# A change to a kernel

A Trainium2 kernel in raw Bass. Each change is traced through the code before it is run; then its result is given, and at the end why.

## The inputs

From the reference program:

~~~python
kernel_name = 'mk_seq_postln_d1_jaxref_r8_557d6e'
~~~

The reference program's inputs, by name, type and shape:

~~~text
L0_attn_x: float32 [8, 512, 128]
L0_attn_Wq: float32 [128, 128]
L0_attn_Wk: float32 [128, 64]
L0_attn_Wv: float32 [128, 64]
L0_attn_Wo: float32 [128, 128]
L0_attn_lambda_q1: float32 [4]
L0_attn_lambda_k1: float32 [4]
L0_attn_lambda_q2: float32 [4]
L0_attn_lambda_k2: float32 [4]
L0_attn_rms_w: float32 [8]
L0_ffn_router_w: float32 [128, 8]
L0_ffn_router_b: float32 [8]
L0_ffn_w1: float32 [8, 128, 1024]
L0_ffn_w2: float32 [8, 512, 128]
~~~

## The kernel

This version passes the check below. Parts that the changes do not touch are left out, as marked.

~~~python
import math
from contextlib import ExitStack
import numpy as np
import concourse.bass as bass
from concourse import mybir
F32 = mybir.dt.float32
BF16 = mybir.dt.bfloat16
U32 = mybir.dt.uint32
I32 = mybir.dt.int32
ALU = mybir.AluOpType
ACT = mybir.ActivationFunctionType
AX = mybir.AxisListType
B, T, E = 8, 512, 128
P = 128
H, KVH = 16, 8
HD = E // H // 2
NI = T // P
NX = 8
FFN = 512
NF = FFN // P
LAMBDA_INIT = 0.8 - 0.6 * math.exp(-0.3 * 12)
RMS_EPS, LN_EPS = 1e-6, 1e-5
MASKED = -1e30
BIG = 3e38
MINUS_ONES = float(np.uint32(0xBF80BF80).view(np.float32))
Q_PART = [0, 0, 0, 1, 1, 2]
K_PART = [0, 1, 2, 0, 1, 0]
TERMS = len(Q_PART)
L = 64
NB = T // L
KROWS = TERMS * HD
MAXROWS = 3
VW = 2 * HD + 1
SUPER = KVH // 2
NS = B * SUPER
CH = [0, 8, 1, 7, 2, 6, 3, 5, 4]
NC = len(CH)
NU = 2 * NC
LAG = 2
PHASES = NS + LAG
STEPS = [(0, 1), (2, 3), (3, 2), (4, 5), (5, 4), (6, 7), (7, 6), (8, 8)]
PIECES = [(0, 0, 256), (0, 256, T), (2, 448, T), (1, 64, 288), (1, 288, T), (4, 384, T), (3, 128, T), (5, 192, T),
          (6, 320, T), (7, 256, T)]
PV_AT = {3: [0], 5: [1, 2], 6: [3], 7: [4, 5], 8: [6]}
PV_TAIL_AT = {0: [7], 1: [8, 9]}
NPV = len(PIECES)
WARM_WAIT = 46
WARM = [[3, 3, 0, 3, 3, 3, 3, 3, 5], [3, 3, 0, 3, 3, 3, 3, 3, 3], [3, 3, 1]]
NEWTON = 15
FLOOR = 2 * HD * RMS_EPS
SLOT = 256
NSLOT = B * T // SLOT + NX - 1
NTILE = B * T // P
PAD = T + SLOT
REGION = B * T + PAD
GROUP_BATCH = [B - 3, B - 2, B - 1]
FULL = [-((NX * (SLOT - 1) - T * (b + 1)) // SLOT) for b in GROUP_BATCH[:2]]
COUNT = [FULL[0], FULL[1] - FULL[0], NSLOT - FULL[1]]
FIRST = [0, FULL[0], FULL[1]]
BLOCKS = B * T // P + NX - 1 - 2 * FULL[1]
SHORT = 2 * COUNT[2] - BLOCKS
PAIRS = COUNT[2] - SHORT
ORDER = list(range(COUNT[2]))
COLUMN = list(range(FIRST[2])) + [FIRST[2] + i for i in ORDER]
WIDE = [2] * FIRST[2] + [2 if i < PAIRS else 1 for i in ORDER]
def before(j, steps):
    return sum(steps(i) for i in range(j))
def ln_before(j):
    return before(j, lambda i: 2 + 3 * WIDE[i])
def norm_before(j):
    return before(j, lambda i: WIDE[i])
def roots_before(j):
    return before(j, lambda i: 1 + WIDE[i])
def outs_before(j, par):
    return before(j, lambda i: 16 * WIDE[i] if i % 2 == par else 0)
SORTED_ROWS = NX * REGION + PAD
RING = 4
WRING = 10
LAST = NSLOT - 2
XW = E + 2
PAIR_USES = [(2, "turn_max", 1), (4, "turn_ot", 3)]
BATCH_USES = [(2, "q", -4), (2, "k", -3), (2, "v", -2)]
FOR_DVE = ("wo", "router", "rank")
CHAIN = {"turn_attn": (8, 6), "wo": (9, 6), "norm": (10, 1), "turn_x1": (10, 6), "router": (11, 2),
         "chances": (11, 6), "rank": (12, 1), "sort": (12, 3)}
CHAIN_SHORT = {"turn_attn": (8, 2), "wo": (8, 4), "norm": (8, 5), "turn_x1": (9, 1), "router": (9, 3),
               "chances": (9, 4), "rank": (9, 6), "sort": (9, 7)}
CHAIN_USES = ["turn_attn", "wo", "turn_x1", "router", "rank"]
TAIL = [("turn_ot", NS - 1)] + [(name, B - 1) for name in CHAIN_USES]
TAIL_NO = {use: n for n, use in enumerate(TAIL)}
CHAIN_GROUP = {**CHAIN, "rank": (12, 2), "sort": (12, 6)}
JOBS = {"guess": (7, 8, 3), "stats": (9, 14, 6), "choose": (11, 6, 8), "chance": (12, 0, 2),
        "place": (12, 4, 3)}
JOBS_SHORT = {"stats": (8, 9), "choose": (9, 7), "chance": (9, 12), "place": (9, 13)}
def jobs_at(g, u):
    for b in range(B - 1):
        for name, (lag, first, steps) in JOBS.items():
            if b == B - 3 and name == "place":
                first = 8
            if b == B - 2 and name in JOBS_SHORT:
                lag, first = JOBS_SHORT[name]
                if (SUPER * b + lag, first) == (g, u):
                    for k in range(steps):
                        yield name, b, k
            else:
                k = (g - SUPER * b - lag) * NU + u - first
                if 0 <= k < steps:
                    yield name, b, k
def chain_at(name, g, t):
    for b in range(B - 1):
        lag, slot = {B - 3: CHAIN_GROUP, B - 2: CHAIN_SHORT}.get(b, CHAIN)[name]
        if (SUPER * b + lag, slot) == (g, t):
            return b
    return None
def uses(g, t):
    found = []
    for slot, name, lag in PAIR_USES:
        if slot == t and 0 <= g - lag < NS and (name, g - lag) not in TAIL_NO:
            found.append((name, g - lag))
    for slot, name, lag in BATCH_USES:
# ... lines 121 to 128 left out
def rings():
    nat, st, nat_out, st_out = {}, {}, 0, 0
    nat_at, st_at = [], []
    for g in range(PHASES):
        for t in range(NC):
            if g < NS:
                for u in (2 * t, 2 * t + 1):
                    nat["max", g, u] = len(nat_at)
                    nat_out += 1
                    nat_at.append(nat_out)
            if 0 <= g - LAG < NS:
                for u in (2 * t, 2 * t + 1):
                    st["exp", g - LAG, u] = len(st_at)
# ... lines 142 to 153 left out
NAT_NO, ST_NO, NAT_OUT, ST_OUT = rings()
NAT_RING, ST_RING = 3, 4
def build(nc, xT, x, wq, wv, wo, lam, rms, router_w, router_b, w12, c_rope, c_sign, c_ident, c_mask, c_tri, c_iota,
          c_rows, c_pad, out):
    with ExitStack() as ctx:
        def sb(name, shape, dt=F32):
            return ctx.enter_context(nc.sbuf_tensor(name, shape, dt))
        def bank(name, width=512):
            return ctx.enter_context(nc.psum_tensor(name, [P, width], F32))
        def sem(name):
            return ctx.enter_context(nc.semaphore(name))
        qk_parts = nc.dram_tensor("qk_parts", (B, 2, TERMS, HD // 2, 2, SUPER * 2, 4, T), BF16).ap()
        max_rows = nc.dram_tensor("max_rows", (NS, 2, 3, 2, 2, NB, L), BF16).ap()
        x_sorted = nc.dram_tensor("x_sorted", (SORTED_ROWS, XW), F32).ap()
# ... lines 168 to 183 left out
        lam_d = sb("lam_d", [P, 4])
# ... lines 185 to 191 left out
        xr = sb("xr", [P, 4, T])
        rot = sb("rot", [P, 2, T])
# ... lines 194 to 230 left out
        BT = [P, NI, NX]
        logit = sb("logit", BT)
        less = sb("less", BT)
        chance = sb("chance", BT)
        coded = sb("coded", BT)
        chosen = sb("chosen", [P, 2, NI, NX], BF16)
# ... lines 237 to 244 left out
        NG = max(COUNT)
# ... lines 246 to 265 left out
        NL = COUNT[2]
# ... lines 267 to 282 left out
        XS = RING * SLOT // P * XW
        wbuf = sb("wbuf", [P, RING, 3 * FFN])
        xr_flat = xr[:, :, :].rearrange("p i t -> p (i t)")
        xs = xr_flat[:, 0:XS].rearrange("p (n a d) -> p n a d", n=RING, a=SLOT // P)
        xst = xr_flat[:, XS:XS + 2 * SLOT].rearrange("p (n t) -> p n t", n=2)
# ... lines 288 to 307 left out
        s_const = sem("s_const")
        s_kminus = sem("s_kminus")
        s_xt = sem("s_xt")
        s_xn = sem("s_xn")
        s_half = sem("s_half")
        s_mzero = sem("s_mzero")
        s_vzero = sem("s_vzero")
        s_lam = sem("s_lam")
        s_lexp = sem("s_lexp")
        s_won = sem("s_won")
        s_first = sem("s_first")
        s_xr = sem("s_xr")
        s_swap = sem("s_swap")
        s_rot = sem("s_rot")
        s_split = [sem("s_split_q"), sem("s_split_k")]
        s_written = [sem("s_written_q"), sem("s_written_k")]
        s_vaug = sem("s_vaug")
        s_qd = [sem(f"s_qd{i}") for i in range(SUPER)]
        s_kd = [sem(f"s_kd{i}") for i in range(SUPER)]
        s_nat = sem("s_nat")
        s_nfree = sem("s_nfree")
        s_mt = sem("s_mt")
        s_msp = sem("s_msp")
        s_mw = sem("s_mw")
        s_mrow = [sem(f"s_mrow{i}") for i in range(SUPER)]
# ... lines 333 to 374 left out
        RT_STEPS = 12
        def wait(eng, s, n):
            if not isinstance(n, int) or n > 0:
                eng.wait_ge(s, n)
        def nat_wait(eng, no):
            if no >= NAT_RING:
                eng.wait_ge(s_nfree, NAT_OUT[no - NAT_RING])
        def st_wait(eng, no):
            if no >= ST_RING:
                eng.wait_ge(s_sfree, ST_OUT[no - ST_RING])
        def place(name, n):
            if (name, n) in TAIL_NO:
                return pv_b, s_tail, TAIL_NO[name, n], s_tfree
            if name in FOR_DVE:
                return nat_b[NAT_NO[name, n] % NAT_RING], s_nat, NAT_NO[name, n], s_nfree
            return st_b[ST_NO[name, n] % ST_RING], s_st, ST_NO[name, n], s_sfree
        def emptied(eng, name, n):
            if (name, n) in TAIL_NO:
                eng.wait_ge(s_tfree, TAIL_NO[name, n] + 1)
            elif name in FOR_DVE:
                eng.wait_ge(s_nfree, NAT_OUT[NAT_NO[name, n]])
            else:
                eng.wait_ge(s_sfree, ST_OUT[ST_NO[name, n]])
        def batch_of(g, lag):
            b = (g - lag) // SUPER
            return b if (g - lag) % SUPER == 0 and 0 <= b < B else None
        def over(a, shape, axis):
            return a.unsqueeze(axis).to_broadcast(shape)
# ... lines 403 to 414 left out
        ALL_CONST = 16 * len(consts)
        TERMS_OF = [sorted(enumerate(parts_of), key=lambda of: of[1]) for parts_of in (Q_PART, K_PART)]
        PART_DONE = [1, 3, 4]
        ROPE_ORDER, ROPE_BANK = [0, 2, 1, 3], [2, 3, 5, 6, 7, 4]
        def rotated(bn, a):
            return 6 * (bn - 1) + 3 * a
        def write_part(eng, bn, a, only, done=None):
            wait(eng, s_split[a], 4 * bn + PART_DONE[only])
            for term, part in TERMS_OF[a]:
                if part == only:
                    eng.dma_start(qk_parts[bn, a, term].rearrange("d f x w t -> (d f x w) t"),
                                  parts[:, a, part, :]).then_inc(done or s_written[a], 16)
        def write_parts(eng, bn, a):
            for part in range(len(PART_DONE)):
                write_part(eng, bn, a, part)
        def group_of(s, r):
            return L * (s % SUPER // 2) + L // 2 * r
        def load_rows(eng, dst, s, a, done):
            for r in range(2):
                lo = group_of(s, r)
                eng.dma_start(dst[lo:lo + KROWS, s % 2].rearrange("p v j t -> p (v j t)"),
                              qk_parts[s // SUPER, a, :, :, :, 2 * (s % SUPER) + r].rearrange("m d f w t -> (m d f) (w t)"))\
                    .then_inc(done, 16)
        STORED = 16 * TERMS
        EARLY = 16 * K_PART.count(0)
        def written(a, batches):
            return STORED * batches - (EARLY if a and batches else 0)
        LOADED = 16 * 2
        MAXED = 16 * 2
        @block.sync
        def _(sp):
            def max_out(s):
                wait(sp, s_sfree, ST_OUT[ST_NO["turn_max", s]])
                for j in range(2):
                    sp.dma_start(max_rows[s, :, :, :, j].rearrange("r k v q l -> (r k v) q l"),
                                 mturn[:, L * j:L * j + L]).then_inc(s_mw, 16)
            def max_in(s):
                wait(sp, s_mw, 32 * (s + 1))
                for r in range(2):
                    lo = group_of(s, r) + KROWS
                    sp.dma_start(qd[lo:lo + MAXROWS, s % 2].rearrange("p v j t -> p (v j t)"),
                                 max_rows[s, r].rearrange("k v j q l -> k (v j q l)")).then_inc(s_mrow[s % SUPER], 16)
            sp.dma_start(xt_s[:, :], xT[:, 0]).then_inc(s_xt, 16)
            def swap(bn, a):
                wait(sp, s_sfree, ST_OUT[ST_NO["qk"[a], bn]])
                for half in range(2):
                    lo, other = P // 2 * half, P // 2 * (1 - half)
                    sp.dma_start(xr[lo:lo + P // 2, 2 * a + 1, :], rot[other:other + P // 2, a, :]).then_inc(s_swap, 16)
            def operands(s):
                b, q = s // SUPER, s % SUPER
                if s >= SUPER:
                    wait(sp, s_st, ST_NO["exp", s - SUPER, NU - 1] + 1)
                for a, dst, done in ((1, kd, s_kd), (0, qd, s_qd)):
                    if s or a:
                        wait(sp, s_written[a], written(a, b + 1))
                        load_rows(sp, dst, s, a, done[q])
            sp.dma_start(bits[:, :, :], c_mask).then_inc(s_bits, 16)
            write_parts(sp, 0, 0)
            write_part(sp, 0, 1, 2)
            sp.wait_ge(s_kminus, 1)
            sp.wait_ge(s_early, EARLY)
            operands(0)
            sp.wait_ge(s_first, 3)
            sp.dma_start(xt_s[:, :], xT[:, 1]).then_inc(s_xt, 16)
            for g in range(PHASES):
                if g == 2:
                    sp.dma_start(x_sorted[NX * REGION:SORTED_ROWS, :], c_pad).then_inc(s_spare, 16)
                if g + 1 < NS:
                    operands(g + 1)
                if 0 <= g - 1 < NS:
                    max_out(g - 1)
                for a in range(2):
                    if batch_of(g, a - 4):
                        swap(batch_of(g, a - 4), a)
                if 0 <= g - 1 < NS:
                    max_in(g - 1)
                for a in range(2):
                    if batch_of(g, a - 3):
                        write_parts(sp, batch_of(g, a - 3), a)
                b = batch_of(g, -2)
                if b and b + 1 < B:
                    wait(sp, s_sfree, ST_OUT[ST_NO["v", b]])
                    sp.dma_start(xt_s[:, :], xT[:, b + 1]).then_inc(s_xt, 16)
                for b in range(B - 1):
                    if g == SUPER * b + (CHAIN_SHORT if b == B - 2 else CHAIN)["wo"][0] + 1:
                        emptied(sp, "wo", b)
                        sp.dma_start(xn[:, :, :], x[(b + 1) * T:(b + 2) * T, :].rearrange("(i p) d -> p i d", p=P))\
                            .then_inc(s_xn, 16)
            def weights(j):
                if j in FIRST:
                    sp.wait_ge(s_es, FIRST.index(j) + 1)
                if j == RING:
                    sp.wait_ge(s_pv, NPV * NS)
                wait(sp, s_y, j - WRING + 1)
                c = COLUMN[j]
                row = sp.value_load(es_i[0:1, c:c + 1], min_val=0, max_val=(NX - 1) * P)
                sp.dma_start(w_slots[j % WRING], w12[bass.ds(row, P), :]).then_inc(s_wg[j % WRING], 16)
            AHEAD = {RING: list(range(RING, FIRST[2])), FIRST[2]: [FIRST[2]]}
# ... lines 513 to 545 left out
        def _(pe):
            def nat_bank(s, u):
                return nat_b[NAT_NO["max", s, u] % NAT_RING]
            def st_bank(s, u):
                return st_b[ST_NO["exp", s, u] % ST_RING]
            def mask(bk, lo, h, wide, table, first, step, cols, start):
                for c in range(2):
                    pe.matmul(bk[L * c:L * c + L, :].rearrange("p (n t) -> p n t", t=L)[:, first:first + step * (wide - 1) + 1:step, cols],
                              unit_h[lo:lo + L // 2, h, :], table[lo:lo + L // 2, h, 0:wide, cols],
                              start=start, stop=True, skip_group_check=not start)
            def nat_mask(s, u):
                i = CH[u // 2]
                bk, lo = nat_bank(s, u), group_of(s, u % 2)
                first, step, wide = (NB - 1 - i, i, 2) if 0 < i < NB else (NB - 1, 1, 1)
                mask(bk, lo, 0, wide, mask_h, first, step, slice(0, L), True)
                mask(bk, lo, 1, wide, mask_h, first, step, slice(L // 2, L), False)
            def nat_part(s, u, second):
                i = CH[u // 2]
                bk, lo, wa = nat_bank(s, u), group_of(s, u % 2), L * (NB - i)
                n, cols, keys = (i - 1, slice(wa, T), T - wa) if second else (NB - 1 - i, slice(0, wa), wa)
                for c in range(2):
                    m = pe.matmul(bk[L * c:L * c + L, cols], qd[lo:lo + KROWS, s % 2, second, c, L * n:L * n + L],
                                  kd[lo:lo + KROWS, s % 2, second, c, 0:keys],
                                  start=False, stop=True, skip_group_check=True)
                return m
            def st_mask(s, u):
                i = CH[u // 2]
                bk, lo = st_bank(s, u), group_of(s, 1 - u % 2)
                step, wide = (NB - i, 2) if 0 < i < NB else (NB, 1)
                mask(bk, lo, 1, wide, turned_h, 0, step, slice(0, L), True)
                mask(bk, lo, 0, wide, turned_h, 0, step, slice(0, L // 2), False)
            def st_part(s, u, second):
                i = CH[u // 2]
                bk, lo, wa = st_bank(s, u), group_of(s, 1 - u % 2), L * (NB - i)
                n, cols, queries = (NB - i, slice(wa, T), slice(wa, T)) if second else (i, slice(0, wa), slice(L * i, T))
                for c in range(2):
                    m = pe.matmul(bk[L * c:L * c + L, cols],
                                  kd[lo:lo + KROWS + MAXROWS, s % 2, second, c, L * n:L * n + L],
                                  qd[lo:lo + KROWS + MAXROWS, s % 2, second, c, queries],
                                  start=False, stop=True, skip_group_check=True)
                return m
# ... lines 587 to 630 left out
            def project_first(a, bk):
                wait(pe, s_xr, 2)
                for c in range(4):
                    lo, f = 32 * c, c % 2
                    pe.matmul(bk[lo:lo + 32, :], wq_s[:, 2 * a, lo:lo + 32], xr[:, 2 * f, :], start=True, stop=False)
                wait(pe, s_xr, 4)
                wait(pe, s_sign, 16 + a + 1)
                for c in range(4):
                    lo, f = 32 * c, c % 2
                    m = pe.matmul(bk[lo:lo + 32, :], wq_s[:, 2 * a + 1, lo:lo + 32], xr[:, 2 * f + 1, :], start=False,
                                  stop=True)
                return m
            def project_v(bk):
                for i in range(NI):
                    m = pe.matmul(bk[:, L * i:L * i + L], xt_s[:, i * P:(i + 1) * P], wv_s[:, :], start=True, stop=True)
                return m
# ... lines 647 to 703 left out
            def warm(n):
                for _ in range(n):
                    pe.matmul(pv_b[:, :], ident_b, bits[:, 2:6, :].rearrange("p h t -> p (h t)"), start=True, stop=True)
# ... lines 707 to 735 left out
            def turn_x(j):
                k, n = j // RING, j % RING
                if j == 0:
                    wait(pe, s_sfree, ST_OUT[-1])
                wait(pe, s_xs[n], 16 * (k + 1))
                wait(pe, s_xst, j)
                for a in range(WIDE[j]):
                    m = pe.transpose(banks[4][:, a * P:(a + 1) * P], xs[:, n, a, 0:E], ident[:, :])
                m.then_inc(s_xturn, 1)
# ... lines 745 to 759 left out
            def down(j):
                n = j % RING
                wait(pe, s_u, NF * (j + 1))
                if j >= 2:
                    wait(pe, s_ln, ln_before(j - 2) + 1 + WIDE[j - 2])
                for a in range(WIDE[j]):
                    for f in range(NF):
                        m = pe.matmul(banks[5 + n % 2][:, a * P:(a + 1) * P],
                                      u_s[:, n % 2, f, a * P:(a + 1) * P],
                                      w_slots[j % WRING][:, 2 * FFN + f * P:2 * FFN + (f + 1) * P],
                                      start=f == 0, stop=f == NF - 1)
                m.then_inc(s_y, 1)
# ... lines 772 to 805 left out
        def _(act):
# ... lines 807 to 810 left out
            def exp(s, u):
                pos, r = u // 2, 1 - u % 2
                no = ST_NO["exp", s, u]
                wait(act, s_st, no + 1)
                if s:
                    piece = max(n for n in range(NPV) if pos in STEPS[PIECES[n][0]])
                    wait(act, s_pv, NPV * (s - 1) + piece + 1)
                nc.scalar.activation(prob[:, pos, r, :], st_b[no % ST_RING][:, :], ACT.Exp,
                                     scale=HD ** -0.5).then_inc(s_sfree, 1)
            def take_v(src, bn, done):
                for j in range(2):
                    for h in range(2):
                        nc.scalar.activation(v_aug[L * j:L * j + L, bn % 2, :, h:NB:2, VW * j:VW * j + 2 * HD],
                                             src[L * h:L * h + L, 0:NI * L]
                                             .rearrange("p (i k v) -> p k i v", k=KVH, v=2 * HD),
                                             ACT.Copy).then_inc(done, 1)
            def take(name, n):
                if name in FOR_DVE:
                    return
                bk, done, no, free = place(name, n)
                wait(act, done, no + 1)
                if name == "v":
                    wait(act, s_pv, NPV * SUPER * (n - 1))
                    take_v(bk, n, s_sfree)
                    return
                if name == "turn_max":
                    wait(act, s_mw, 32 * n)
                    dst, src = mturn[:, :], bk[0:96, 0:P // 2].bitcast(BF16)
                elif name == "turn_ot":
                    q = n % SUPER
                    if q == 0 and n:
                        wait(act, s_post, 4 * (n // SUPER - 1) + 1)
                    dst = on_s[:, :, 2 * q:2 * q + 2, :, :].rearrange("p i k r c -> p i (k r) c")
                    src = bk[:, :].rearrange("p (i t c) -> p i t c", i=NI, t=4)[:, :, :, 0:2 * VW]
                elif name == "turn_attn":
                    if n:
                        emptied(act, "wo", n - 1)
                    dst, src = dt_s[:, :], bk[:, :]
                elif name in "qk":
                    a = "qk".index(name)
                    wait(act, s_split[a], 4 * n)
                    dst, src = rot[:, a, :], bk[:, :]
                else:
                    if n:
                        emptied(act, "router", n - 1)
                    dst, src = x1t[:, :], bk[:, :]
                nc.scalar.activation(dst, src, ACT.Copy).then_inc(free, 1)
            def chances(b):
                wait(act, s_rt, RT_STEPS * b + 2)
                wait(act, s_rt, RT_STEPS * (b - 1) + 9)
                nc.scalar.activation(chance[:, :, :].rearrange("p i e -> p (i e)"),
                                     less[:, :, :].rearrange("p i e -> p (i e)"), ACT.Exp).then_inc(s_rexp, 1)
            def take_ot(s):
                wait(act, s_pv, NPV * (s + 1))
                nc.scalar.activation(ot[:, :], pv_b[:, :], ACT.Copy).then_inc(s_ot, 1)
            def part(a, k):
                if k == 0:
                    wait(act, s_first, a + 1)
                wait(act, s_split[a], 2 * k)
                nc.scalar.activation(parts[:, a, k, :], (banks[a][:, :], rest[:, a, :])[k], ACT.Copy)\
                    .then_inc(s_split[a], 1)
            for i in range(2):
                wait(act, s_spread, 4 + i + 1)
                nc.scalar.activation(rope[:, i, :], banks[ROPE_BANK[4 + i]][:, :], ACT.Copy).then_inc(s_rows, 1)
            for a in range(2):
                for k in range(2):
                    part(a, k)
            write_part(act, 0, 1, 1)
            act.wait_ge(s_first, 3)
            act.wait_ge(s_vzero, 3)
            take_v(banks[4], 0, s_vaug)
            wait(act, s_written[0], STORED)
            load_rows(act, qd, 0, 0, s_qd[0])
            act.wait_ge(s_qd[0], LOADED)
            for dst, src in consts:
                nc.scalar.dma_start(dst, src).then_inc(s_const, 16)
            nc.scalar.dma_start(xn[:, :, :], x[0:T, :].rearrange("(i p) d -> p i d", p=P)).then_inc(s_xn, 16)
            act.wait_ge(s_lam, 2)
            nc.scalar.activation(lam_d[:, 2:4], lam_d[:, 0:2], ACT.Exp).then_inc(s_lexp, 1)
            for g in range(PHASES):
                for t in range(NC):
                    if t == 2 and 0 <= g - LAG - 1 < NS:
                        take_ot(g - LAG - 1)
                    if 0 <= g - LAG < NS:
                        exp(g - LAG, 2 * t)
                        exp(g - LAG, 2 * t + 1)
                    for name, n in uses(g, t):
                        take(name, n)
                    b = chain_at("chances", g, t)
                    if b is not None:
                        chances(b)
            def normalise(j):
                n = j % RING
                wait(act, s_rs2, roots_before(j + 1))
                wait(act, s_outs[n % 2], outs_before(j, j % 2))
                for a in range(WIDE[j]):
                    nc.scalar.activation(ynorm[:, n % 2, a, :], ymix[:, n % 2, a, :], ACT.Identity,
                                         bias=shift2[:, n % 2, a:a + 1],
                                         scale=rstd2[:, n % 2, a:a + 1]).then_inc(s_norm, 1)
            def take_x(j):
                wait(act, s_xturn, j + 1)
                wait(act, s_h, NF * (j - 1))
                nc.scalar.copy(xst[:, j % 2, 0:P * WIDE[j]], banks[4][:, 0:P * WIDE[j]]).then_inc(s_xst, 1)
            def silu(j):
                for f in range(NF):
                    if (j, f) == (3, 2):
                        normalise(0)
                    if (j, f) == (3, NF - 1):
                        chances(B - 1)
                    wait(act, s_h, NF * j + f + 1)
                    wait(act, s_u, NF * (j - 1) + f + 1)
                    nc.scalar.activation(sa[:, f, 0:P * WIDE[j]], banks[f][:, 0:P * WIDE[j]], ACT.Silu).then_inc(s_silu, 1)
            take_ot(NS - 1)
            take("turn_ot", NS - 1)
            silu(0)
            take_x(1)
# ... lines 927 to 947 left out
        def _(pool):
            pool.memset(half[:, :], -0.5).then_inc(s_half, 1)
            pool.memset(kd[:, :, :, :, :].rearrange("p n v j t -> p (n v j t)").bitcast(F32), MINUS_ONES)\
                .then_inc(s_kminus, 1)
            pool.memset(v_aug[:, :, :, :, :].rearrange("p b k n v -> p (b k n v)"), 0.0).then_inc(s_vzero, 1)
            for j in range(2):
                pool.wait_ge(s_vzero, j + 1)
                pool.memset(v_aug[L * j:L * j + L, :, :, :, VW * j + 2 * HD:VW * j + VW]
                            .rearrange("p b k n v -> p (b k n) v"), 1.0).then_inc(s_vzero, 1)
            def rotate(bn, a):
                n = rotated(bn, a)
                wait(pool, s_sfree, ST_OUT[ST_NO["qk"[a], bn]])
                nc.gpsimd.tensor_tensor(xr[:, 2 * a, :], rot[:, a, :], rope[:, 0, :], ALU.mult).then_inc(s_rot, 1)
                wait(pool, s_swap, 32 * (2 * (bn - 1) + a + 1))
                nc.gpsimd.tensor_tensor(xr[:, 2 * a + 1, :], xr[:, 2 * a + 1, :], rope[:, 1, :], ALU.mult).then_inc(s_rot, 1)
                wait(pool, s_rot, n + 2)
                nc.gpsimd.tensor_tensor(rot[:, a, :], xr[:, 2 * a, :], xr[:, 2 * a + 1, :], ALU.add).then_inc(s_rot, 1)
            def split(bn, a, k):
                wait(pool, s_split[a], 4 * bn + k)
                if k == 0:
                    wait(pool, s_rot, rotated(bn, a) + 3)
                if k != 1:
                    wait(pool, s_written[a], written(a, bn))
                if a and k == 0 and bn == 1:
                    pool.wait_ge(s_early, EARLY)
                if k == 0:
                    m = nc.gpsimd.tensor_copy(parts[:, a, 0, :], rot[:, a, :])
                elif k == 1:
                    m = nc.gpsimd.tensor_tensor(rest[:, a, :], rot[:, a, :], parts[:, a, 0, :], ALU.subtract)
                elif k == 2:
                    m = nc.gpsimd.tensor_copy(parts[:, a, 1, :], rest[:, a, :])
# ... lines 979 to 981 left out
            def split_max(s):
# ... lines 983 to 985 left out
                if s:
                    wait(pool, s_sfree, ST_OUT[ST_NO["turn_max", s - 1]])
                nc.gpsimd.tensor_copy(msplit[:, :, 0, :], src).then_inc(s_msp, 1)
                wait(pool, s_msp, n + 1)
# ... lines 990 to 995 left out
            NH = NI * KVH * 2
            values = on_s[:, :, :, :, :].rearrange("p i k r (j v) -> p (i k r) j v", v=VW)
            heads = at[:, :, :].rearrange("p (n j) v -> p n j v", j=2)
            def over_total(b):
                emptied(pool, "turn_ot", SUPER * b + SUPER - 1)
                if b == 0:
                    pool.wait_ge(s_lam, 3)
                wait(pool, s_post, 4 * b)
                nc.gpsimd.tensor_scalar(low[:, :], values[:, :, 0, 2 * HD], lam_n[:, 0:1], None, ALU.mult)\
# ... lines 1005 to 1013 left out
            def difference(b):
                wait(pool, s_post, 4 * b + 1)
                wait(pool, s_low, 2 * b + 2)
                nc.gpsimd.tensor_tensor(dif[:, :, :], heads[:, :, 0, :], heads[:, :, 1, :], ALU.add).then_inc(s_post, 1)
                wait(pool, s_floor, 3 * b + 1)
                nc.gpsimd.tensor_tensor(floor[:, :], both[:, :], both[:, :], ALU.mult).then_inc(s_floor, 1)
                wait(pool, s_floor, 3 * b + 2)
                nc.gpsimd.tensor_scalar(floor[:, :], floor[:, :], FLOOR, None, ALU.mult).then_inc(s_floor, 1)
# ... lines 1022 to 1034 left out
            def inverse_root(b):
                n = NEWTON * b
                for k in range(3):
                    m = n + 3 + 4 * k
                    wait(pool, s_newton, m)
                    nc.gpsimd.tensor_tensor(ny[:, :], rinv[:, :], rinv[:, :], ALU.mult).then_inc(s_newton, 1)
                    wait(pool, s_newton, m + 1)
                    nc.gpsimd.tensor_tensor(ny[:, :], ny[:, :], nv[:, :], ALU.mult).then_inc(s_newton, 1)
                    wait(pool, s_newton, m + 2)
                    nc.gpsimd.tensor_scalar(ny[:, :], ny[:, :], 1.5, None, ALU.add).then_inc(s_newton, 1)
                    wait(pool, s_newton, m + 3)
                    nc.gpsimd.tensor_tensor(rinv[:, :], rinv[:, :], ny[:, :], ALU.mult).then_inc(s_newton, 1)
            def rms_norm(b):
                wait(pool, s_newton, NEWTON * (b + 1))
                wait(pool, s_post, 4 * b + 3)
                if b:
                    wait(pool, s_sfree, ST_OUT[ST_NO["turn_attn", b - 1]])
                nc.gpsimd.tensor_tensor(dn[:, :, :], dif[:, :, :],
                                        rinv[:, :].unsqueeze(2).to_broadcast([P, NH, 2 * HD]), ALU.mult)\
                    .then_inc(s_post, 1)
# ... lines 1055 to 1067 left out
            def sort(b):
                wait(pool, s_x1, NI * (b + 1))
                pool.wait_ge(s_zero, 3)
                wait(pool, s_rt, RT_STEPS * b + 10)
                wait(pool, s_pos, b + 1)
                if b == B - 1:
                    wait(pool, s_padded, 16 * NX)
                for n in range(NI * b, NI * b + NI):
                    nc.gpsimd.indirect_dma_start(out=x_sorted,
                                                 out_offset=bass.IndirectOffsetOnAxis(pos_u[:, n:n + 1], 0),
                                                 in_=x1_all[:, n, :], in_offset=None)\
                        .then_inc(s_scat[max(0, b - GROUP_BATCH[0])], 16)
# ... lines 1080 to 1115 left out
            def scatter(j):
                if j < LAST:
                    pool.wait_ge(s_norm, norm_before(j + 1))
                else:
                    pool.wait_ge(s_last, j - LAST + 1)
                for a in range(WIDE[j]):
                    nc.gpsimd.indirect_dma_start(out=out, out_offset=bass.IndirectOffsetOnAxis(row_u[:, j, a:a + 1], 0),
                                                 in_=ynorm[:, j % 2, a, :], in_offset=None)\
                        .then_inc(s_outs[j % 2], 16)
            def spread(j):
                par, w = j % 2, WIDE[j]
                pool.wait_ge(s_ln, ln_before(j + 1))
                wait(pool, s_norm, norm_before(j - 1))
                nc.gpsimd.tensor_tensor(rstd2[:, par, 0:w], var2[:, par, 0:w], half[:, 0:w], ALU.pow).then_inc(s_rs2, 1)
                if j >= LAST:
                    return
                pool.wait_ge(s_rs2, roots_before(j) + 1)
                for a in range(w):
                    nc.gpsimd.tensor_scalar(shift2[:, par, a:a + 1], bag2[:, par, a, 0:1], rstd2[:, par, a:a + 1],
                                            -1.0, ALU.mult, ALU.mult).then_inc(s_rs2, 1)
# ... lines 1136 to 1154 left out
        def _(dve):
            V = nc.vector
# ... lines 1157 to 1160 left out
            def first_rest(a, k):
                wait(dve, s_split[a], 2 * k + 1)
                src, dst = ((banks[a][:, :], rest[:, a, :]), (rest[:, a, :], parts[:, a, 2, :]))[k]
                V.tensor_tensor(dst, src, parts[:, a, k, :], ALU.subtract).then_inc(s_split[a], 1)
            dve.wait_ge(s_xt, 16)
            for a in range(2):
                for n in (2 * a, 2 * a + 1):
                    dve.wait_ge(s_spread, n + 1)
                    V.tensor_tensor(xr[:, ROPE_ORDER[n], :], xt_s[:, :], banks[ROPE_BANK[n]][:, :], ALU.mult)\
                        .then_inc(s_xr, 1)
                if a == 0:
                    dve.wait_ge(s_sign, 16)
                    dve.wait_ge(s_wq, 16)
                V.tensor_tensor(wq_s[:, 2 * a + 1, :], wq_s[:, 2 * a + 1, :], sign[:, :], ALU.mult)\
                    .then_inc(s_sign, 1)
            V.memset(mr[:, :, :, :, :].rearrange("p a r i n -> p (a r i n)"), -BIG).then_inc(s_mzero, 1)
            for a in range(2):
                for k in range(2):
                    first_rest(a, k)
            NH = NI * KVH * 2
            def head_constants():
                dve.wait_ge(s_const, ALL_CONST)
                V.tensor_tensor(lam_p[:, :, :], lam_s[:, 0:4:2, :], lam_s[:, 1:4:2, :], ALU.mult).then_inc(s_lam, 1)
                dve.wait_ge(s_lam, 1)
                V.tensor_reduce(lam_d[:, 0:2], lam_p[:, :, :], AX.X, ALU.add).then_inc(s_lam, 1)
                dve.wait_ge(s_lexp, 1)
                V.tensor_scalar(lam_n[:, :], lam_d[:, 3:4], lam_d[:, 2:3], -LAMBDA_INIT, ALU.subtract, ALU.add)\
                    .then_inc(s_lam, 1)
                V.tensor_scalar(rms_c[:, :], rms_s[:, :], (1.0 - LAMBDA_INIT) * math.sqrt(2 * HD), None, ALU.mult)\
                    .then_inc(s_lam, 1)
                dve.wait_ge(s_lam, 4)
                V.tensor_scalar(wo_n[:, :], wo_s[:, :], rms_c[:, 0:1], None, ALU.mult).then_inc(s_won, 1)
                V.tensor_copy(x1_all[:, :, E + 1].bitcast(U32), io_token).then_inc(s_zero, 1)
            def first_guess(b, k):
                n = NEWTON * b
                if k == 0:
                    wait(dve, s_ss, b + 1)
                    wait(dve, s_newton, n)
# ... lines 1199 to 1206 left out
            def row_max(s, u):
                no, i = NAT_NO["max", s, u], CH[u // 2]
                if u < 2:
                    wait(dve, s_mt, 2 * (s - 1))
                wait(dve, s_nat, no + 1)
                V.tensor_reduce(mr[:, s % 2, u % 2, i, i:i + NB],
                                nat_b[no % NAT_RING][:, :].rearrange("p (n t) -> p n t", t=L), AX.X, ALU.max)\
                    .then_inc(s_nfree, 1)
            def pair_max(s):
                wait(dve, s_nfree, NAT_OUT[NAT_NO["max", s, NU - 1]])
                wait(dve, s_msp, 4 * (s - 2) + 2)
                V.tensor_reduce(mt[:, s % 2, :, 0, ::-1], mr[:, s % 2, :, 0:NB, 0:NB], AX.X, ALU.max).then_inc(s_mt, 1)
                V.tensor_reduce(mt[:, s % 2, :, 1, :], mr[:, s % 2, :, 1:NC, NB:2 * NB], AX.X, ALU.max).then_inc(s_mt, 1)
            def take(name, n):
# ... lines 1221 to 1233 left out
                else:
                    if n in GROUP_BATCH:
                        V.tensor_copy(total[:, n - GROUP_BATCH[0], :], bk[:, NI * NX:NI * NX + NX]).then_inc(s_total, 1)
                    V.tensor_tensor(coded[:, :, :], bk[:, 0:NI * NX].rearrange("p (i e) -> p i e", i=NI),
                                    over(io_region, BT, 1), ALU.add).then_inc(free, 1)
            def stats(b, k):
                if k < NI:
                    emptied(dve, "wo", b)
                    V.bn_stats(bst[:, k, :], res[:, k, :]).then_inc(s_bn, 1)
                else:
                    wait(dve, s_bn, 8 * b + 4)
                    if k == NI:
                        dve.nop(nofuse=True)
                    for i in (2 * (k - NI), 2 * (k - NI) + 1):
                        V.bn_aggr(bag[:, i, :], bst[:, i, :]).then_inc(s_bn, 1)
            def choose(b, k):
                n, new = RT_STEPS * b, chosen[:, b % 2, :, :]
                wait(dve, s_rt, n + k)
# ... lines 1252 to 1272 left out
            def chance_of(b, k):
                wait(dve, s_rt, RT_STEPS * b + 8 + k)
                if k == 0:
                    wait(dve, s_rexp, b + 1)
                    V.tensor_reduce(rsum[:, :], chance[:, :, :], AX.X, ALU.add).then_inc(s_rt, 1)
                else:
                    V.reciprocal(x1_all[:, NI * b:NI * b + NI, E], rsum[:, :]).then_inc(s_rt, 1)
            def place_of(b, k):
                wait(dve, s_rt, RT_STEPS * b + 10 + k)
                if k == 0:
                    emptied(dve, "rank", b)
                    V.tensor_tensor(place_f[:, :, :], coded[:, :, :], chosen[:, b % 2, :, :], ALU.mult)\
                        .then_inc(s_rt, 1)
                elif k == 1:
                    V.tensor_reduce(pos_f[:, :], place_f[:, :, :], AX.X, ALU.add).then_inc(s_rt, 1)
                else:
                    V.tensor_copy(pos_u[:, NI * b:NI * b + NI], pos_f[:, :]).then_inc(s_pos, 1)
                    if b in GROUP_BATCH[:2]:
                        group(GROUP_BATCH.index(b))
            def job(name, b, k):
                if name == "guess":
                    first_guess(b, k)
                elif name == "stats":
                    stats(b, k)
                elif name == "choose":
                    choose(b, k)
                elif name == "chance":
                    chance_of(b, k)
                else:
                    place_of(b, k)
            group_steps = [0]
            def step(ins):
                group_steps[0] += 1
                ins.then_inc(s_group, 1)
                dve.wait_ge(s_group, group_steps[0])
            def rows_of_batch(b):
                wait(dve, s_x1, NI * b)
                wait(dve, s_rstd, 2 * b + 2)
                for i in range(NI):
                    V.tensor_scalar(x1_all[:, NI * b + i, 0:E], res[:, i, :], bag[:, i, 0:1], rstd[:, i:i + 1],
                                    ALU.subtract, ALU.mult).then_inc(s_x1, 1)
# ... lines 1314 to 1380 left out
            def valid_rows():
                n = COUNT[2]
                per, lanes = [P, n, NX], [P, n, SLOT // P]
                step(V.tensor_tensor(last[:, 0:NX], io_region, total[:, 2, :], ALU.add))
                step(V.tensor_tensor(dlast[:, :], last[:, 1:NX + 1], last[:, 0:NX], ALU.subtract))
                step(V.tensor_tensor(pm[:, 0:n, :], past[:, 0:n, :], over(dlast[:, :], per, 1), ALU.mult))
                step(V.tensor_reduce(sums[:, 0:n], pm[:, 0:n, :], AX.X, ALU.add))
                step(V.scalar_tensor_tensor(sums2[:, 0:n], sums[:, 0:n], last[:, 0:1], base_f[:, 0:n],
                                            ALU.add, ALU.subtract))
                V.tensor_tensor(valid[:, :, :], over(io_lane, lanes, 1), over(sums2[:, 0:n], lanes, 2), ALU.is_lt)\
                    .then_inc(s_valid, 1)
            dve.wait_ge(s_mzero, 3)
            for g in range(PHASES):
                for u in range(NU):
                    if g < NS:
                        row_max(g, u)
                    if u % 2:
                        for name, n in uses(g, u // 2):
                            take(name, n)
                    for name, b, k in jobs_at(g, u):
                        job(name, b, k)
                if g < NS:
                    pair_max(g)
                if g == 0:
                    head_constants()
            b7 = B - 1
            values = on_s[:, :, :, :, :].rearrange("p i k r (j v) -> p (i k r) j v", v=VW)
            heads = at[:, :, :].rearrange("p (n j) v -> p n j v", j=2)
            per_head = [P, NH, 2 * HD]
            def last_difference():
                emptied(dve, "turn_ot", NS - 1)
                wait(dve, s_post, 4 * b7)
                V.tensor_tensor(heads[:, :, 0, :], values[:, :, 0, 0:2 * HD], over(values[:, :, 1, 2 * HD], per_head, 2),
                                ALU.mult).then_inc(s_low, 1)
                V.scalar_tensor_tensor(heads[:, :, 1, :], values[:, :, 1, 0:2 * HD], lam_n[:, 0:1],
                                       over(values[:, :, 0, 2 * HD], per_head, 2), ALU.mult, ALU.mult).then_inc(s_post, 1)
                wait(dve, s_floor, 3 * b7)
# ... lines 1418 to 1427 left out
            def last_sum():
                wait(dve, s_post, 4 * b7 + 3)
                wait(dve, s_newton, NEWTON * b7)
                V.tensor_reduce(ss[:, :], sq[:, :, :], AX.X, ALU.add).then_inc(s_ss, 1)
# ... lines 1432 to 1456 left out
            def last_variance():
                wait(dve, s_bn, 8 * B)
                wait(dve, s_rstd, 2 * b7)
                V.tensor_scalar(vare[:, :], bag[:, :, 1], LN_EPS, None, ALU.add).then_inc(s_rstd, 1)
            def take_x(j):
                wait(dve, s_xturn, j + 1)
                wait(dve, s_h, NF * (j - 1))
                V.tensor_copy(xst[:, j % 2, 0:P * WIDE[j]], banks[4][:, 0:P * WIDE[j]]).then_inc(s_xst, 1)
# ... lines 1465 to 1488 left out
            def last_rows_out(j):
                par = j % 2
                wait(dve, s_rs2, roots_before(LAST) + j - LAST + 1)
                wait(dve, s_outs[par], outs_before(j, par))
                V.tensor_scalar(ynorm[:, par, 0, :], ymix[:, par, 0, :], bag2[:, par, 0, 0:1], rstd2[:, par, 0:1],
                                ALU.subtract, ALU.mult).then_inc(s_last, 1)
            def gate(j, blocks=range(NF), turn_next=True):
                for f in blocks:
                    if f == NF - 1 and turn_next and j + 1 < NSLOT:
                        take_x(j + 1)
                    wait(dve, s_silu, NF * j + f + 1)
                    if f == 0:
                        wait(dve, s_y, j - 1)
                    cols = P * WIDE[j]
                    V.tensor_tensor(u_s[:, j % 2, f, 0:cols], sa[:, f, 0:cols], banks[f][:, SLOT:SLOT + cols], ALU.mult)\
                        .then_inc(s_u, 1)
# ... lines 1505 to 1548 left out
def kernel(L0_attn_x, L0_attn_Wq, L0_attn_Wk, L0_attn_Wv, L0_attn_Wo, L0_attn_lambda_q1, L0_attn_lambda_k1,
# ... lines 1550 to 1573 left out
    to_rows = np.tile(np.concatenate([np.repeat(np.eye(4), P, 1)] + own, 1), (3, 1)).astype(ml_dtypes.bfloat16)
    before = (np.arange(P)[:, None] < np.arange(P)[None, :]).astype(f)
# ... lines 1576 to 1592 left out
    arrays = {
# ... lines 1594 to 1597 left out
        "rms": np.tile(np.asarray(L0_attn_rms_w), H)[:, None],
# ... lines 1599 to 1610 left out
    args = [nc.dram_tensor(k, v.shape, mybir.dt.from_np(v.dtype), kind="ExternalInput").ap()
            for k, v in arrays.items()]
    args.append(nc.dram_tensor("out_dram", (B * T + NSLOT * SLOT, E), F32, kind="ExternalOutput").ap())
# ... lines 1614 to 1617 left out
~~~

## The check

Each version is built for the chip and then run in the instruction-level simulator with its race detector on. The run must end, and the outputs must be finite and agree with the reference within bounds. A version can fail by a data race, a semaphore race, a deadlock, NaN or inf, wrong values, a read of memory that it has not written, or a refusal by the build. The simulator fills memory that was never written with NaN and refuses most reads of bytes that still belong to an earlier tile.

## Change 1, to the kernel above

~~~diff
--- before.py
+++ after.py
@@ -78,7 +78,7 @@
 WRING = 10
 LAST = NSLOT - 2
 XW = E + 2
-PAIR_USES = [(2, "turn_max", 1), (4, "turn_ot", 3)]
+PAIR_USES = [(4, "turn_max", 1), (4, "turn_ot", 3)]
 BATCH_USES = [(2, "q", -4), (2, "k", -3), (2, "v", -2)]
 FOR_DVE = ("wo", "router", "rank")
 CHAIN = {"turn_attn": (8, 6), "wo": (9, 6), "norm": (10, 1), "turn_x1": (10, 6), "router": (11, 2),
@@ -89,7 +89,7 @@
 TAIL = [("turn_ot", NS - 1)] + [(name, B - 1) for name in CHAIN_USES]
 TAIL_NO = {use: n for n, use in enumerate(TAIL)}
 CHAIN_GROUP = {**CHAIN, "rank": (12, 2), "sort": (12, 6)}
-JOBS = {"guess": (7, 8, 3), "stats": (9, 14, 6), "choose": (11, 6, 8), "chance": (12, 0, 2),
+JOBS = {"guess": (7, 8, 3), "stats": (9, 16, 6), "choose": (11, 6, 8), "chance": (12, 0, 2),
         "place": (12, 4, 3)}
 JOBS_SHORT = {"stats": (8, 9), "choose": (9, 7), "chance": (9, 12), "place": (9, 13)}
 def jobs_at(g, u):
@@ -317,7 +317,7 @@
         s_won = sem("s_won")
         s_first = sem("s_first")
         s_xr = sem("s_xr")
-        s_swap = sem("s_swap")
+        s_swap = [sem("s_swap_q"), sem("s_swap_k")]
         s_rot = sem("s_rot")
         s_split = [sem("s_split_q"), sem("s_split_k")]
         s_written = [sem("s_written_q"), sem("s_written_k")]
@@ -459,7 +459,7 @@
                 wait(sp, s_sfree, ST_OUT[ST_NO["qk"[a], bn]])
                 for half in range(2):
                     lo, other = P // 2 * half, P // 2 * (1 - half)
-                    sp.dma_start(xr[lo:lo + P // 2, 2 * a + 1, :], rot[other:other + P // 2, a, :]).then_inc(s_swap, 16)
+                    sp.dma_start(xr[lo:lo + P // 2, 2 * a + 1, :], rot[other:other + P // 2, a, :]).then_inc(s_swap[a], 16)
             def operands(s):
                 b, q = s // SUPER, s % SUPER
                 if s >= SUPER:
@@ -481,12 +481,11 @@
                     sp.dma_start(x_sorted[NX * REGION:SORTED_ROWS, :], c_pad).then_inc(s_spare, 16)
                 if g + 1 < NS:
                     operands(g + 1)
-                if 0 <= g - 1 < NS:
-                    max_out(g - 1)
                 for a in range(2):
                     if batch_of(g, a - 4):
                         swap(batch_of(g, a - 4), a)
                 if 0 <= g - 1 < NS:
+                    max_out(g - 1)
                     max_in(g - 1)
                 for a in range(2):
                     if batch_of(g, a - 3):
@@ -885,8 +884,6 @@
             for dst, src in consts:
                 nc.scalar.dma_start(dst, src).then_inc(s_const, 16)
             nc.scalar.dma_start(xn[:, :, :], x[0:T, :].rearrange("(i p) d -> p i d", p=P)).then_inc(s_xn, 16)
-            act.wait_ge(s_lam, 2)
-            nc.scalar.activation(lam_d[:, 2:4], lam_d[:, 0:2], ACT.Exp).then_inc(s_lexp, 1)
             for g in range(PHASES):
                 for t in range(NC):
                     if t == 2 and 0 <= g - LAG - 1 < NS:
@@ -899,6 +896,9 @@
                     b = chain_at("chances", g, t)
                     if b is not None:
                         chances(b)
+                if g == 0:
+                    act.wait_ge(s_lam, 2)
+                    nc.scalar.activation(lam_d[:, 2:4], lam_d[:, 0:2], ACT.Exp).then_inc(s_lexp, 1)
             def normalise(j):
                 n = j % RING
                 wait(act, s_rs2, roots_before(j + 1))
@@ -958,7 +958,7 @@
                 n = rotated(bn, a)
                 wait(pool, s_sfree, ST_OUT[ST_NO["qk"[a], bn]])
                 nc.gpsimd.tensor_tensor(xr[:, 2 * a, :], rot[:, a, :], rope[:, 0, :], ALU.mult).then_inc(s_rot, 1)
-                wait(pool, s_swap, 32 * (2 * (bn - 1) + a + 1))
+                wait(pool, s_swap[a], 32 * bn)
                 nc.gpsimd.tensor_tensor(xr[:, 2 * a + 1, :], xr[:, 2 * a + 1, :], rope[:, 1, :], ALU.mult).then_inc(s_rot, 1)
                 wait(pool, s_rot, n + 2)
                 nc.gpsimd.tensor_tensor(rot[:, a, :], xr[:, 2 * a, :], xr[:, 2 * a + 1, :], ALU.add).then_inc(s_rot, 1)
@@ -1178,11 +1178,12 @@
                 for k in range(2):
                     first_rest(a, k)
             NH = NI * KVH * 2
-            def head_constants():
+            def lambda_sums():
                 dve.wait_ge(s_const, ALL_CONST)
                 V.tensor_tensor(lam_p[:, :, :], lam_s[:, 0:4:2, :], lam_s[:, 1:4:2, :], ALU.mult).then_inc(s_lam, 1)
                 dve.wait_ge(s_lam, 1)
                 V.tensor_reduce(lam_d[:, 0:2], lam_p[:, :, :], AX.X, ALU.add).then_inc(s_lam, 1)
+            def head_constants():
                 dve.wait_ge(s_lexp, 1)
                 V.tensor_scalar(lam_n[:, :], lam_d[:, 3:4], lam_d[:, 2:3], -LAMBDA_INIT, ALU.subtract, ALU.add)\
                     .then_inc(s_lam, 1)
@@ -1402,6 +1403,8 @@
                 if g < NS:
                     pair_max(g)
                 if g == 0:
+                    lambda_sums()
+                if g == 1:
                     head_constants()
             b7 = B - 1
             values = on_s[:, :, :, :, :].rearrange("p i k r (j v) -> p (i k r) j v", v=VW)
~~~

### Trace

**Step 1. The hunks, in order.**
- `PAIR_USES`: turn_max moves from slot 2 to slot 4. This touches the PSUM ring numbers `ST_NO`/`ST_OUT`, `mturn`, `s_sfree`, `s_st`.
- `JOBS["stats"]`: (9, 14) becomes (9, 16), on DVE (`bst`, `bag`, `s_bn`).
- `s_swap` becomes a list of two semaphores; `swap` and `rotate` follow.
- SP loop: `max_out(g - 1)` now comes after `swap`.
- ACT: the `lam_d[:, 2:4]` Exp moves from before the phases to the end of g = 0.
- DVE: `head_constants` is cut into `lambda_sums` (after g = 0) and the rest (after g = 1).

**Step 2. Turn_max at slot 4: numbering.** `uses(g, t)` yields ("turn_max", g - 1) at t = 4, ahead of ("turn_ot", g - 3). ACT's `take` walks `uses` and takes bank and count from `place`. At g = 1 the k use (slot 2) now comes before turn_max 0, so they should exchange ring numbers 1 and 2. At g = 32 slot 4 holds turn_max 31, and turn_ot 29 follows. The bodies of `uses` and `rings` are partly left out. The printed consumers all look up `ST_NO`/`ST_OUT` instead of holding literals, so counts move with the table.

**Step 3. Could the exchanged first banks strike a preamble reader?** `st_wait` waits only for `no >= ST_RING` (4), so numbers 0 to 3 get no ring wait. ACT's preamble reads `banks[4]` in `take_v`, and `turn_x` shows that bank 4 belongs to the ST uses. Which ST number falls on bank 4, and what PE waits on before k at g = 1, lies in left-out lines. On ACT `take_v` precedes a wait for `s_qd[0]`, a DMA round trip, and every later take; the printed part shows no conflicting write. This stays a residual doubt, since a DMA issue alone is not a completion order for `take_v`.

**Step 4. Mturn and qd.** ACT waits `s_mw, 32 * n` before writing `mturn`: n = 0 needs nothing, n = 1 needs 32, n = 31 needs 992. `max_out(n)` waits for that take's `ST_OUT`, then issues two DMAs of 16, and `max_in(n)` waits 32(n + 1). The next `max_out` comes after that wait on SP, so no two strips share an open count. `max_in(g - 1)` still follows `operands(g - 1)`, which waited for exp of s - 4; the qd rows are free. exp of s runs at phase s + 2, while `max_in(s)` is issued at s + 1, the last at g = 32 for exp at 33. The later slot costs time only.

**Step 5. Could the new slot close a cycle with turn_ot or the chain?** turn_max needs `msplit` from Pool, which needs `pair_max(g - 1)` from the end of DVE's phase g - 1. It still precedes turn_ot in slot 4, so ACT's `s_post` wait for `on_s` stays behind it. At g = 32, turn_attn of batch 6 (slot 2) now precedes turn_max 31. Its data come from Pool's `rms_norm(6)`; the visible waits there are `s_newton`, `s_post`, and `ST_OUT` of turn_attn 5. None asks for turn_max 31. `split_max(31)` asks for turn_max 30, from g = 31. No cycle appears.

**Step 6. Stats.** For b = 0: k = 0, 1 at g = 9, u = 16, 17; k = 2 to 5 at g = 10, u = 0 to 3. For b = 5: g = 29 and 30. Batch 6 uses `JOBS_SHORT`, starting at g = 32, u = 9. Six steps still run, in order: four `bn_stats`, then two steps with two `bn_aggr` each behind `s_bn, 8 * b + 4`. The wo take (slot 6, u = 13) is earlier on DVE, and `emptied(dve, "wo", b)` orders the read of `res`. Does PE need x1 before DVE reaches u = 3? turn_x1 is at slot 6 of phase 10, so the producer lies ahead even with PE three NAT banks in front. Pool's `layer_norm` is left out; its norm entry at slot 1 may wait a little longer, but DVE's visible stats steps do not wait on it. bst and bag get four phases between batches.

**Step 7. The swap counts.** `batch_of(g, a - 4)` gives q of batch 1 at g = 0, k of batch 1 at g = 1, then every four phases to batch 7. Each call adds 2 × 16 to `s_swap[a]`, so after bn the value is 32·bn: 32, then 128 for bn = 4, and 224 for bn = 7. `rotate` waits exactly that. Could q of bn + 1 increment while the bn wait is open? Its DMA waits for ACT's take, and that take waits `s_split[a], 4 * n` with n = bn + 1. Those splits are Pool's work after `rotate(bn, a)`, so the wait has passed. The Trainium skill's page on DMA warns about two DMAs sharing a semaphore; both halves are awaited in full at 32, so partial counts do no harm. The split also removes q and k from one count.

**Step 8. SP order.** At g = 0, SP waits for q at slot 2; at g = 1 for k at slot 2, then turn_max 0 at slot 4. That matches ACT's order. With the old SP order kept, `swap` would have stood behind slot 4, so the move shortens a path. Does q or k need `max_out` of the same phase? ACT's q take waits only on PE and `s_split`. If Pool does `split_max` before or after `rotate`, both directions finish: `swap` does not need `msplit`.
The reads `rot[other...]` still follow `s_sfree`, and Pool overwrites `rot` only after the `s_swap[a]` wait.

**Step 9. Lambda.** DVE end of g = 0: `s_const` full, product (`s_lam` 1), wait, reduce (`s_lam` 2). ACT end of g = 0 waits 2, writes `lam_d[:, 2:4]`, `s_lexp` 1. DVE end of g = 1 waits `s_lexp` 1, then lam_n makes 3 and rms_c makes 4.
Cycle? DVE's phase 0 needs PE's row-max banks, and ACT's only visible phase-0 work, the q take, precedes its wait, so PE's ring is not blocked. DVE's phase 1 does not need anything of ACT beyond phase 1 takes, and ACT goes on after `s_lam` 2. The third increment follows `s_lexp`, so ACT's wait for 2 is met by one set.
ACT's old wait before the loop also held its q take behind DVE's phase 0. `rot` and the bank need only `s_st` and `s_split[0]` ≥ 4, both still written out (four increments from `part` and `first_rest`).

**Step 10. Readers of the delayed constants.** `over_total(0)` waits `s_lam` 3; its data come with turn_ot 3 at g = 6. `sort` waits `s_zero` 3 at g = 12. `wo_n` carries `s_won` and is first used near g = 9. `io_region` readers on DVE come after `lambda_sums`, which holds the `s_const` wait at g = 0. All are later than g = 1.

**Step 11. Build.** One more semaphore, no new SBUF or PSUM, no new operand.

**Step 12. Weighing.** No fault follows from the printed lines. The riskiest new access is the first PE write of k and turn_max into exchanged ST banks, whose guards are partly unseen; for later rounds `st_wait` with `ST_OUT` closes it. The swap count is closed by `wait(act, s_split[a], 4 * n)`. The version is expected to pass.

Verdict before the run: it passes the check (chance of passing: 82 in 100).

### Result

The version passed the check.

## Why change 1 passed

A near version failed with a semaphore race:

~~~text
SemaphoreRace: SP (I-88) increments semaphore 120:s_swap from 32 to 48 and is not ordered after Pool (I-16979)'s wait for it >= 32, which can be met by SP (I-79) (incremented it to 16), SP (I-80) (incremented it to 32) and also by SP (I-80) (incremented it to 32) and this update: on hardware the wait may pass after either.
~~~

From that version to this one:

~~~diff
--- before.py
+++ after.py
@@ -318,5 +318,5 @@
         s_first = sem("s_first")
         s_xr = sem("s_xr")
-        s_swap = sem("s_swap")
+        s_swap = [sem("s_swap_q"), sem("s_swap_k")]
         s_rot = sem("s_rot")
         s_split = [sem("s_split_q"), sem("s_split_k")]
@@ -460,5 +460,5 @@
                 for half in range(2):
                     lo, other = P // 2 * half, P // 2 * (1 - half)
-                    sp.dma_start(xr[lo:lo + P // 2, 2 * a + 1, :], rot[other:other + P // 2, a, :]).then_inc(s_swap, 16)
+                    sp.dma_start(xr[lo:lo + P // 2, 2 * a + 1, :], rot[other:other + P // 2, a, :]).then_inc(s_swap[a], 16)
             def operands(s):
                 b, q = s // SUPER, s % SUPER
@@ -959,5 +959,5 @@
                 wait(pool, s_sfree, ST_OUT[ST_NO["qk"[a], bn]])
                 nc.gpsimd.tensor_tensor(xr[:, 2 * a, :], rot[:, a, :], rope[:, 0, :], ALU.mult).then_inc(s_rot, 1)
-                wait(pool, s_swap, 32 * (2 * (bn - 1) + a + 1))
+                wait(pool, s_swap[a], 32 * bn)
                 nc.gpsimd.tensor_tensor(xr[:, 2 * a + 1, :], xr[:, 2 * a + 1, :], rope[:, 1, :], ALU.mult).then_inc(s_rot, 1)
                 wait(pool, s_rot, n + 2)
~~~

The easiest place to break was Pool's swap wait once `swap` moved ahead of `max_out`. In the near version q and k shared `s_swap`. `swap` holds the one increment of `s_swap` that the diff had to change. In SP's order I-79 and I-80 are q's two halves for batch 1 (16, 32), and I-88, 32 to 48, is the first half of k's swap for batch 1. That DMA waits only for ACT's take of k, and nothing printed in that take requires Pool to have passed its q wait for 32, or q's two halves to have landed. So k's increment could help meet that wait while a q half was still outstanding. The rule is the message's; the Trainium skill's DMA page gives the same danger for two DMAs in flight on one semaphore.

In the kernel before change 1, `max_out(0)` stood before k's swap. It waits for turn_max 0, which likely follows Pool's rotation of q; that call order is left out.

Here `s_swap[a]` holds one operand, and `wait(pool, s_swap[a], 32 * bn)` counts its two halves per batch. The next increment on it is batch bn + 1. ACT's take for that waits `wait(act, s_split[a], 4 * n)`. Those splits start with `wait(pool, s_rot, rotated(bn, a) + 3)`, after the swap wait. Chip behaviour is not run.

The trace in hindsight. The forecast was right. Step 7 decided it: it asked whether batch bn + 1 could increment early and closed that with `s_split[a], 4 * n`. It did not connect the need for two semaphores with the `max_out` move. Step 6 is false in "bst and bag get four phases between batches": batch 5 starts at g = 29, u = 16 and batch 6 at g = 32, u = 9, which is 47 u-steps, under three phases of 18. The order still held in the run. Steps 2, 3, 5 and 6 leaned on bodies left out in whole or in part (`uses`, `rings`, `split_max`, `layer_norm`). The pass settles, for the simulator, step 3's doubt about the banks behind the exchanged ring numbers 1 and 2.

To carry over. When a DMA issue is moved ahead of a wait on its queue, check whether that wait kept its increments behind another engine's open wait on the same semaphore, or behind the increments which that open wait counts; if so, look for separate semaphores and for what orders the next increment on each.
